# A change to a kernel

A Trainium2 kernel in raw Bass. Each change is traced through the code before it is run; then its result is given, and at the end why.

## The inputs

From the reference program:

~~~python
kernel_name = 'mk_seq_preln_d2_jaxref_r8_ab8d63'
~~~

The reference program's inputs, by name, type and shape:

~~~text
L0_attn_x: float32 [1, 1024, 256]
L0_attn_Wq: float32 [256, 256]
L0_attn_Wk: float32 [256, 256]
L0_attn_Wv: float32 [256, 256]
L0_attn_Wo: float32 [256, 256]
L0_ffn_w_gate_up: float32 [2048, 256]
L0_ffn_w_down: float32 [256, 1024]
L1_attn_wq: float32 [256, 2048]
L1_attn_wk: float32 [256, 512]
L1_attn_wv: float32 [256, 512]
L1_attn_wo: float32 [2048, 256]
L1_ffn_w_fc: float32 [1024, 256]
L1_ffn_w_proj: float32 [256, 1024]
~~~

## The kernel

This version passes the check below. Parts that the changes do not touch are left out, as marked.

~~~python
from contextlib import ExitStack
import concourse.bass as bass
from concourse import mybir
F32 = mybir.dt.float32
F32R = mybir.dt.float32r
F16 = mybir.dt.float16
BF16 = mybir.dt.bfloat16
ALU = mybir.AluOpType
ACT = mybir.ActivationFunctionType
AX = mybir.AxisListType
P = 128
BANK = 512
LN_EPS = 1e-5
BIT_EPS = 1e-6
Q_B = 128.0
MASKED = -1e30
def transformer_program(nc, x_in, wq_a, wk_a, wv_a, wo_a, w_gate_up, w_down,
                        wq_b, wk_b, wv_b, wo_b, w_fc, w_proj, cos_in, sin_in, out):
    T, C = x_in.shape[1], x_in.shape[2]
    NT = T // P
    KC = C // P
    F = w_down.shape[1]
    NF = F // P
    HEAD = 64
    NG = wk_b.shape[1] // HEAD
    NH = wq_b.shape[1] // HEAD
    assert NH == 4 * NG and T == 1024 and C == 256 and F == 1024
    base = (nc.sbuf_base + 31) // 32 * 32
    def sb(name, kb, shape, dt):
        return nc.alloc_sbuf_tensor_at(name, [P] + shape, dt, offset=base + int(kb * 1024))
    x = sb("x", 0, [NT, C], F32)
    xnT_hi = sb("xnT_hi", 8, [KC, T], F32R)
# ... lines 33 to 64 left out
    above = sb("above", 202, [2 * F], F16)
    tern = sb("tern", 56, [2, 2 * F], F16)
    fcT = sb("fcT", 96.5, [NF, KC, P], F16)
    pjT = sb("pjT", 100.5, [KC, NF, P], F16)
    rope_nat = sb("rope_nat", 34, [T], F32)
    cs = sb("cs", 38, [NT, P], F32)
    wv_nat = sb("wv_nat", 42, [KC, NG * HEAD], F32)
    wv_diag = sb("wv_diag", 54, [P], F32)
    wv_hi = sb("wv_hi", 46, [KC, NG * HEAD], F32R)
    wv_lo = sb("wv_lo", 50, [KC, NG * HEAD], F32R)
    v_hi = sb("v_hi", 80, [NT, NG, HEAD + 1], F16)
    v_lo = sb("v_lo", 88.25, [NT, NG * HEAD], F16)
    KQ = 5 * HEAD
    wkq_hi = sb("wkq_hi", 64.5, [KC, KQ], F32R)
    wkq_lo = sb("wkq_lo", 67, [KC, KQ], F32R)
    wo_nat = sb("wo_nat", 69.5, [2, C], F32)
    wo_hi = sb("wo_hi", 71.5, [2, C], F32R)
    wo_lo = sb("wo_lo", 73.5, [2, C], F32R)
    wkq_nat = sb("wkq_nat", 75.5, [KC, KQ], F32)
    t_cos = [sb(f"t_cos{b}", 35 + 1.25 * b, [5, HEAD], F32) for b in range(2)]
    t_sin = [sb(f"t_sin{b}", 124 + 1.25 * b, [5, HEAD], F32) for b in range(2)]
    roped = sb("roped", 112, [NT, 3 * P], F32)
    k_hi = [sb(f"k_hi{b}", 138 + 8 * b, [T], F32R) for b in range(2)]
    k_lo = [sb(f"k_lo{b}", 142 + 8 * b, [T], F32R) for b in range(2)]
    q_hi = [sb(f"q_hi{p}", 154 + 8 * p, [T], F32R) for p in range(2)]
    q_lo = [sb(f"q_lo{p}", 158 + 8 * p, [T], F32R) for p in range(2)]
    probs = [sb(f"probs{b}", 42 + 9 * b, [18 * P], F32) for b in range(2)]
    p16_hi = [sb(f"p16_hi{b}", 186 + 9 * b, [18 * P], F16) for b in range(2)]
    p16_lo = [sb(f"p16_lo{b}", 190.5 + 9 * b, [18 * P], F16) for b in range(2)]
    pT_hi = [sb(f"pT_hi{b}", kb, [18, P], F16) for b, kb in enumerate((26, 30.5, 104.5))]
    pT_lo = [sb(f"pT_lo{b}", kb, [18, P], F16) for b, kb in enumerate((60, 128, 132.5))]
    o32 = [sb(f"o32{b}", kb, [4, HEAD], F32) for b, kb in enumerate((109.5, 110.5, 78, 79))]
    oT_hi = sb("oT_hi", 170, [2, T], F32R)
    oT_lo = sb("oT_lo", 178, [2, T], F32R)
    scratch = [sb(f"scratch{b}", 139 + 0.5 * b, [P], F32) for b in range(5)]
    y = sb("y", 26, [NT, C], F32)
# ... lines 101 to 107 left out
    bit = sb("bit", 164, [11, NT], F32)
    def col(i, n=1):
        return small[:, i:i + n]
    neg_half = col(0)
    abs_sum = col(1, 2)
    gam = col(3, 2)
    thr = col(5, 2)
    nthr = col(7, 2)
    ngam = col(9, 2)
    wv_max = col(11)
    v_inv = col(13)
    v_scale = col(14)
    wv_all = col(15)
    nmax = small[:, 28:36]
    s_nmax = col(20, 2)
    s_scaled = col(22, 2)
    s_sum = col(24, 2)
    s_rec = col(26, 2)
    lrec = small[:, 44:52].rearrange("p (s u) -> p s u", s=2)
    def mean_of(st, i):
        return moments[:, st, 2 * i:2 * i + 1]
    with ExitStack() as ctx:
        PS = ctx.enter_context(nc.psum_tensor("PS", [P, 8 * BANK], F32))
        def bank(b, n=1):
            return PS[:, b * BANK:(b + n) * BANK]
        def two_chunks(b):
            return bank(b, 2).rearrange("p (m n) -> p m n", m=2)[:, :, 0:C]
        def sem(name):
            return ctx.enter_context(nc.semaphore(name))
# ... lines 137 to 169 left out
        above_done, tern_done = sem("above_done"), sem("tern_done")
        ternT_landed = sem("ternT_landed")
        wv_max_done, wv_all_done, v_scale_done = sem("wv_max_done"), sem("wv_all_done"), sem("v_scale_done")
        wv_diag_done, wv_spread_done = sem("wv_diag_done"), sem("wv_spread_done")
        wv_hi_done, wv_lo_done = sem("wv_hi_done"), sem("wv_lo_done")
        v_done, v_hi_done, v_lo_done = sem("v_done"), sem("v_hi_done"), sem("v_lo_done")
        csT_done, cs_kept = sem("csT_done"), sem("cs_kept")
        wkq_hi_done, wkq_split = sem("wkq_hi_done"), sem("wkq_split")
        wo_hi_done, wo_split = sem("wo_hi_done"), sem("wo_split")
        roped_raw, rope_mul, rope_added = sem("roped_raw"), sem("rope_mul"), sem("rope_added")
        qkT_done, qk_hi_done, qk_lo_done = sem("qkT_done"), sem("qk_hi_done"), sem("qk_lo_done")
        scores_done, nmax_done, exp_done = sem("scores_done"), sem("nmax_done"), sem("exp_done")
        p_hi_done, p_lo_done = sem("p_hi_done"), sem("p_lo_done")
# ... lines 183 to 196 left out
        def rows(w):
            return w.rearrange("(c p) n -> p c n", p=P)
        STEPS = 8 * NG
        PV_LAG = 3
        def of_step(G):
            g, n = G // 8, G % 8
            return g, n, n // 4, n % 4
        def blocks(G, part):
            r = G % 4
            return 4 - r if part else 5 + r
        def q_tile(G, part):
            return blocks(G, part) - 1
        def part_cols(G, part):
            n = 2 * blocks(G, 0)
            return slice(n, 18) if part else slice(0, n)
        JOBS = {0: ("q1t0", "q1t1", "r0"), 1: ("r1", "r2", "ot2"), 2: ("r3", "r4", ""), 3: ("ot3", "r5", "r6"),
                4: ("kt0", "wo0", "r7"), 5: ("", "wo1", "kt1"), 6: ("q0t0", "wo2", "q0t1"), 7: ("ot0", "wo3", "ot1")}
        def owner(G, name):
            g = G // 8
            if name[:2] == "wo" or name in ("ot2", "ot3"):
                return g - 1
            return g if name[:2] in ("ot", "q1") else g + 1
        def job(G, slot):
            if not 0 <= G < STEPS:
                return ""
            name = JOBS[G % 8][slot]
            return name if name and 0 <= owner(G, name) < NG else ""
        RING = []
        for G in range(STEPS):
            RING += [(G, job(G, 0))] if job(G, 0) else []
            RING += [(G, "pv")] if G >= PV_LAG else []
            RING += [(G, job(G, slot)) for slot in (1, 2) if job(G, slot)]
        RING += [(STEPS, "pv"), (STEPS + 1, "pv"), (STEPS + 1, "ot2"), (STEPS + 2, "pv"), (STEPS + 2, "ot3")]
        def side_bank(G, name):
            return 6 + RING.index((G, name)) % 2
        def qk_index(G, name):
            gg = owner(G, name)
            return {"q1t": 4 + 6 * gg, "kt": 6 * gg, "q0t": 2 + 6 * gg}[name[:-1]] + int(name[-1])
        HALVES = [slice(0, BANK), slice(BANK, 2 * BANK)]
        V_BANK = [0, 1, 6, 7, 0, 1, 2, 3]
        SCORE_BANK = ((0, 2), (4, 5))
        Q_SCALE = HEAD ** -0.5
        def both_heads(part):
            first, second = SCORE_BANK[part]
            return bank(first, 2 * (second - first)).rearrange("p (a n) -> p a n", a=2)
        def o_cols(oT, m):
            o = oT[:, m // 2, :]
            if m % 2:
                return o.rearrange("p (a n) -> p a n", a=4)[:, 0::3, :]
            return o[:, 2 * P:6 * P].rearrange("p (a n) -> p a n", a=2)
        block = ctx.enter_context(nc.Block())
        @block.sync
        def _(sp):
# ... lines 250 to 264 left out
            def load_wkq(g):
                sp.dma_start(wkq_nat[:, :, 0:HEAD], rows(wk_b)[:, :, g * HEAD:(g + 1) * HEAD]).then_inc(wkq_landed, 16)
                sp.dma_start(wkq_nat[:, :, HEAD:KQ],
                             rows(wq_b)[:, :, 4 * g * HEAD:4 * (g + 1) * HEAD]).then_inc(wkq_landed, 16)
            def load_wo(g):
                sp.dma_start(wo_nat[:], wo_b[2 * g * P:2 * (g + 1) * P, :].rearrange("(c p) n -> p c n", p=P))\
                  .then_inc(wo_landed, 16)
# ... lines 272 to 274 left out
            sp.dma_start(fcT[:].rearrange("p b q n -> p (b q) n"), tern[:, 0, :], transpose=True)\
              .then_inc(ternT_landed, 16)
            sp.dma_start(pjT[:].rearrange("p c i n -> p (c i) n"), tern[:, 1, :], transpose=True)\
              .then_inc(ternT_landed, 16)
            sp.wait_ge(wkq_split, 1)
            load_wkq(1)
            sp.wait_ge(ternT_landed, 32)
            def transpose_hi(G):
                sp.wait_ge(p_hi_done, 2 * G + 2)
                sp.dma_start(pT_hi[G % 3][:], p16_hi[G % 2][:], transpose=True).then_inc(pT_hi_landed[G % 3], 16)
            def transpose_lo(G):
                sp.wait_ge(p_lo_done, 2 * G + 2)
                sp.dma_start(pT_lo[G % 3][:], p16_lo[G % 2][:], transpose=True).then_inc(pT_lo_landed[G % 3], 16)
# ... lines 288 to 317 left out
            def rstd_pair(st, j, eps):
                v = moments[:, st, 4 * j + 1:4 * j + 4:2]
                pool.wait_ge(moments_done, st * NT + 2 * j + 2)
                nc.gpsimd.tensor_scalar(v, v, eps, None, ALU.add).then_inc(var_eps_done, 1)
                pool.wait_ge(var_eps_done, 4 * st + j + 1)
                nc.gpsimd.tensor_tensor(v, v, neg_half.broadcast_to([P, 2]), ALU.pow).then_inc(rstd_done, 1)
# ... lines 324 to 347 left out
            def rstd(st, i, eps):
                v = moments[:, st, 2 * i + 1:2 * i + 2]
                pool.wait_ge(moments_done, st * NT + i + 1)
                nc.gpsimd.tensor_scalar(v, v, eps, None, ALU.add).then_inc(var_eps_done, 1)
                pool.wait_ge(var_eps_done, (st - 1) * NT + i + 1)
                nc.gpsimd.tensor_tensor(v, v, neg_half, ALU.pow).then_inc(rstd_done, 1)
            def h_low(n):
                pool.wait_ge(h_hi_done, n + 1)
                nc.gpsimd.tensor_tensor(hT_lo[:, n, :], h32[:, n % 3, :], hT_hi[:, n, :].bitcast(F32),
                                        ALU.subtract).then_inc(h_lo_done, 1)
# ... lines 358 to 361 left out
            def split_wkq_low(g):
                pool.wait_ge(wkq_hi_done, g + 1)
                nc.gpsimd.tensor_tensor(wkq_lo[:], wkq_nat[:], wkq_hi[:].bitcast(F32),
                                        ALU.subtract).then_inc(wkq_split, 1)
            def split_wo_low(g):
                pool.wait_ge(wo_hi_done, g + 1)
                nc.gpsimd.tensor_tensor(wo_lo[:], wo_nat[:], wo_hi[:].bitcast(F32), ALU.subtract).then_inc(wo_split, 1)
            def rope_add(r):
                t, b = r % NT, r % 2
                pool.wait_ge(rope_mul, r + 1)
                both = [P, 2, HEAD]
                nc.gpsimd.tensor_tensor(roped[:, t, 0:P].rearrange("p (h d) -> p h d", h=2),
                                        t_cos[b][:, 0:1, :].broadcast_to(both),
                                        t_sin[b][:, 0:1, :].broadcast_to(both), ALU.add)
                nc.gpsimd.tensor_tensor(roped[:, t, P:3 * P], t_cos[b][:, 1:5, :].rearrange("p h d -> p (h d)"),
                                        t_sin[b][:, 1:5, :].rearrange("p h d -> p (h d)"),
                                        ALU.add).then_inc(rope_added, 1)
            def p_low(G, part):
                sl = part_cols(G, part)
                cols = slice(sl.start * P, sl.stop * P)
                pool.wait_ge(p_hi_done, 2 * G + part + 1)
                if G >= 2 and part == 0:
                    pool.wait_ge(pT_lo_landed[(G - 2) % 3], 16 * ((G - 2) // 3 + 1))
                nc.gpsimd.tensor_tensor(p16_lo[G % 2][:, cols], probs[G % 2][:, cols], p16_hi[G % 2][:, cols],
                                        ALU.subtract).then_inc(p_lo_done, 1)
# ... lines 387 to 410 left out
            def z_mean(t):
                pool.wait_ge(gelu_done, t + 1)
                nc.gpsimd.tensor_scalar(bit[:, 9, t:t + 1], bit[:, 8, t:t + 1], -1.0 / F, None,
                                        ALU.mult).then_inc(z_mean_done, 1)
            def z_rstd(t):
                v = bit[:, 10, t:t + 1]
                pool.wait_ge(z_squares_done, t + 1)
                nc.gpsimd.tensor_scalar(v, v, 1.0 / F, BIT_EPS, ALU.mult, ALU.add).then_inc(z_var_done, 1)
                pool.wait_ge(z_var_done, t + 1)
                nc.gpsimd.tensor_tensor(v, v, neg_half, ALU.pow).then_inc(z_rstd_done, 1)
# ... lines 421 to 426 left out
        def _(act):
            def x_high(st, hf, c, b):
                act.wait_ge(xT_done, 4 * st + 2 * hf + c + 1)
                dst = (yT_hi if st == 3 else xnT_hi)[:, c, hf * BANK:(hf + 1) * BANK]
                nc.scalar.copy(dst, bank(b)).then_inc(xT_hi_done, 1)
            def w_high(k):
                act.wait_ge(wT_done, k + 1)
                dst = wguT_hi[:, k % 2, (k // 2) * BANK:(k // 2 + 1) * BANK] if k < 8 else wdnT_hi[:, 2 * (k - 8):2 * (k - 7), :]
                src = bank(4 + k % 4) if k < 8 else bank(4 + k % 4).rearrange("p (i n) -> p i n", i=2)
                nc.scalar.copy(dst, src).then_inc(wT_hi_done, 1)
# ... lines 437 to 445 left out
            for m in range(KC):
                act.wait_ge(soft_dve, 2)
                nc.scalar.activation(attn_a[:, m, :], bank(m)[:, 0:C], ACT.Exp,
                                     bias=s_scaled[:, m:m + 1], scale=8 ** -0.5,
                                     accum_out=s_sum[:, m:m + 1]).then_inc(soft_act, 1)
            x_high(0, 1, 1, 7)
            for k in range(3):
# ... lines 453 to 459 left out
            for k in range(5, 8):
                w_high(k)
            nc.scalar.activation(col(61), s_sum[:, 0:1], ACT.Silu)
            for c in range(KC):
                x_high(1, 0, c, 4 + c)
# ... lines 465 to 488 left out
            def split_wkq_high(g):
                act.wait_ge(wkq_landed, 32 * (g + 1))
                if g:
                    act.wait_ge(roped_raw, NT * g)
                nc.scalar.copy(wkq_hi[:], wkq_nat[:]).then_inc(wkq_hi_done, 1)
            def split_wo_high(g):
                act.wait_ge(wo_landed, 16 * (g + 1))
                if g:
                    act.wait_ge(x_added, 8 + 4 * g)
                nc.scalar.copy(wo_hi[:], wo_nat[:]).then_inc(wo_hi_done, 1)
            def v_high(t):
                act.wait_ge(v_done, t + 1)
                act.wait_ge(v_scale_done, 3)
                nc.scalar.activation(v_hi[:, t, :, 0:HEAD], bank(V_BANK[t]).rearrange("p (g d) -> p g d", g=NG),
                                     ACT.Copy, scale=v_scale).then_inc(v_hi_done, 1)
            def qk_high(which, par, half, b, index):
                act.wait_ge(qkT_done, index + 1)
                if which == "k":
                    nc.scalar.copy(k_hi[par][:, HALVES[half]], bank(b)).then_inc(qk_hi_done, 1)
                else:
                    nc.scalar.mul(q_hi[par][:, HALVES[half]], bank(b), Q_SCALE).then_inc(qk_hi_done, 1)
            def oT_high(gg, m, b):
                act.wait_ge(oT_done, 4 * gg + m + 1)
                nc.scalar.copy(o_cols(oT_hi, m), bank(b).rearrange("p (a n) -> p a n", a=2)).then_inc(oT_hi_done, 1)
            def side(G, slot):
                name = job(G, slot)
                if name[:2] in ("q1", "q0"):
                    qk_high("q", int(name[1]), int(name[-1]), side_bank(G, name), qk_index(G, name))
                elif name[:2] == "kt":
                    qk_high("k", owner(G, name) % 2, int(name[-1]), side_bank(G, name), qk_index(G, name))
                elif name[:2] == "ot":
                    oT_high(owner(G, name), int(name[-1]), side_bank(G, name))
            def exp_unit(G, u):
                part, a = u // 2, u % 2
                w = blocks(G, part) * P
                start = part_cols(G, part).start * P + a * w
                act.wait_ge(nmax_done, 2 * G + part + 1)
                if G >= 2 and u == 0:
                    act.wait_ge(p_lo_done, 2 * (G - 2) + 2)
                src = SCORE_BANK[part][a] * BANK
                nc.scalar.activation(probs[G % 2][:, start:start + w], PS[:, src:src + w], ACT.Exp,
                                     bias=nmax[:, 4 * (G % 2) + u:4 * (G % 2) + u + 1]).then_inc(exp_done, 1)
            def p_high(G, part):
                sl = part_cols(G, part)
                cols = slice(sl.start * P, sl.stop * P)
                act.wait_ge(exp_done, 4 * G + 2 * part + 2)
                if G >= 2 and part == 0:
                    act.wait_ge(pT_hi_landed[(G - 2) % 3], 16 * ((G - 2) // 3 + 1))
                nc.scalar.copy(p16_hi[G % 2][:, cols], probs[G % 2][:, cols]).then_inc(p_hi_done, 1)
            split_wkq_high(0)
            for c in range(KC):
                x_high(2, 0, c, c)
            v_high(0)
            v_high(1)
            for c in range(KC):
                x_high(2, 1, c, 2 + c)
            for t in range(2, NT):
                v_high(t)
            qk_high("k", 0, 0, 4, 0)
            qk_high("q", 0, 0, 6, 1)
            qk_high("k", 0, 1, 5, 2)
            qk_high("q", 0, 1, 7, 3)
            split_wkq_high(1)
            for G in range(STEPS):
                g, n, p, r = of_step(G)
                side(G, 0)
                if G:
                    p_high(G - 1, 1)
                exp_unit(G, 0)
                exp_unit(G, 1)
                side(G, 1)
                exp_unit(G, 2)
                exp_unit(G, 3)
# ... lines 562 to 571 left out
            def z_high(t):
                act.wait_ge(zT_done, t + 1)
                nc.scalar.copy(zT_hi[:, t % 2], bank(4, 2).rearrange("p (i n) -> p i n", i=NF)).then_inc(zT_hi_done, 1)
            def gelu_of(t):
                act.wait_ge(fc_done, t + 1)
                if t >= 2:
                    act.wait_ge(z_squares_done, t - 1)
                nc.scalar.activation(gelu[:, t % 2, :], bank(2 * (t % 2), 2), ACT.Gelu, scale=bit[:, 3, t:t + 1],
                                     accum_out=bit[:, 8, t:t + 1]).then_inc(gelu_done, 1)
            def centre(t):
                act.wait_ge(z_mean_done, t + 1)
                if t >= 2:
                    act.wait_ge(zT_done, t - 1)
                nc.scalar.activation(z[:, t % 2, :], gelu[:, t % 2, :], ACT.Identity,
                                     bias=bit[:, 9, t:t + 1]).then_inc(z_centred, 1)
            def squares(t):
                if t:
                    act.wait_ge(z_squares_done, t)
                nc.scalar.activation(square[:], gelu[:, t % 2, :], ACT.Square, bias=bit[:, 9, t:t + 1],
                                     accum_out=bit[:, 10, t:t + 1]).then_inc(z_squares_done, 1)
# ... lines 592 to 607 left out
        def _(dve):
            def tile_moments(st, i):
                nc.vector.bn_stats(stats[:, 6 * i:6 * i + 6], x[:, i, :]).then_inc(stats_done, 1)
                dve.wait_ge(stats_done, st * NT + i + 1)
                nc.vector.bn_aggr(moments[:, st, 2 * i:2 * i + 2], stats[:, 6 * i:6 * i + 6]).then_inc(moments_done, 1)
            def normalise(st, i):
                dve.wait_ge(rstd_done, 4 * st + i // 2 + 1 if st < 2 else NT + i + 1)
                nc.vector.tensor_scalar(xn[:, i, :], x[:, i, :], mean_of(st, i), moments[:, st, 2 * i + 1:2 * i + 2],
                                        ALU.subtract, ALU.mult).then_inc(xn_done, 1)
            def x_low(st, hf, c, b):
                dve.wait_ge(xT_hi_done, 4 * st + 2 * hf + c + 1)
                sl = slice(hf * BANK, (hf + 1) * BANK)
                nc.vector.tensor_tensor(xnT_lo[:, c, sl], bank(b), xnT_hi[:, c, sl].bitcast(F32),
                                        ALU.subtract).then_inc(xT_lo_done, 1)
# ... lines 622 to 630 left out
            def w_low(k):
                dve.wait_ge(wT_hi_done, k + 1)
                if k < 8:
                    sl = slice((k // 2) * BANK, (k // 2 + 1) * BANK)
                    nc.vector.tensor_tensor(wguT_lo[:, k % 2, sl], bank(4 + k % 4), wguT_hi[:, k % 2, sl].bitcast(F32),
                                            ALU.subtract).then_inc(wT_lo_done, 1)
                else:
                    sl = slice(2 * (k - 8), 2 * (k - 7))
                    nc.vector.tensor_tensor(wdnT_lo[:, sl, :], bank(4 + k % 4).rearrange("p (i n) -> p i n", i=2),
                                            wdnT_hi[:, sl, :].bitcast(F32), ALU.subtract).then_inc(wT_lo_done, 1)
# ... lines 641 to 652 left out
            dve.wait_ge(soft_act, 2)
            nc.vector.reciprocal(s_rec, s_sum).then_inc(soft_dve, 1)
            dve.wait_ge(soft_dve, 3)
            for m in range(KC):
# ... lines 657 to 670 left out
            def add_pair(j, b, count):
                nc.vector.tensor_tensor(x[:, 2 * j:2 * j + 2, :], bank(b).rearrange("p (t n) -> p t n", t=2),
                                        x[:, 2 * j:2 * j + 2, :], ALU.add).then_inc(x_added, 1)
                dve.wait_ge(x_added, count)
            def mixed_add(j):
                dve.wait_ge(mixed_done, j + 1)
                add_pair(j, j, j + 1)
            def mixed_moments(j):
                tile_moments(1, 2 * j)
                tile_moments(1, 2 * j + 1)
            def mixed_pair(j):
                mixed_add(j)
                mixed_moments(j)
# ... lines 684 to 696 left out
            def h_tile(n):
                dve.wait_ge(silu_done, n + 1)
                if n >= 3:
                    dve.wait_ge(h_lo_done, n - 2)
                nc.vector.tensor_tensor(h32[:, n % 3, :], silu[:, n % 2, :], bank(2 * (n % 2) + 1),
                                        ALU.mult).then_inc(h_done, 1)
                dve.wait_ge(h_done, n + 1)
                nc.vector.tensor_copy(hT_hi[:, n, :], h32[:, n % 3, :]).then_inc(h_hi_done, 1)
            def add_down(j):
                dve.wait_ge(down_done, j + 1)
                add_pair(j, 4 + j, 4 + j + 1)
            def ternary(m):
                nat = ((wfc_nat, wpj_nat)[m])[:].rearrange("p a b -> p (a b)")
                if m:
                    dve.wait_ge(tern_done, 1)
                nc.vector.tensor_scalar(above[:], nat, thr[:, m:m + 1], None, ALU.is_gt).then_inc(above_done, 1)
                dve.wait_ge(above_done, m + 1)
                nc.vector.scalar_tensor_tensor(out=tern[:, m, :], in0=nat, scalar=nthr[:, m:m + 1], in1=above[:],
                                               op0=ALU.is_lt, op1=ALU.subtract).then_inc(tern_done, 1)
            for n in range(2 * NF):
# ... lines 717 to 747 left out
                if n == 10:
                    dve.wait_ge(wv_hi_done, 1)
                    nc.vector.tensor_tensor(wv_lo[:], wv_nat[:], wv_hi[:].bitcast(F32),
                                            ALU.subtract).then_inc(wv_lo_done, 1)
                if n == 11:
# ... lines 753 to 761 left out
                if n == 15:
                    normalise(2, 1)
                    normalise(2, 2)
                    normalise(2, 3)
            def v_low(t):
                dve.wait_ge(v_hi_done, t + 1)
                nc.vector.scalar_tensor_tensor(out=v_lo[:, t, :].rearrange("p (g d) -> p g d", g=NG),
                                               in0=bank(V_BANK[t]).rearrange("p (g d) -> p g d", g=NG),
                                               scalar=v_scale, in1=v_hi[:, t, :, 0:HEAD], op0=ALU.mult,
                                               op1=ALU.subtract).then_inc(v_lo_done, 1)
            def rope_products(r, b):
                t, d = r % NT, r % 2
                dve.wait_ge(roped_raw, r + 1)
                if r >= 2:
                    dve.wait_ge(rope_added, r - 1)
                heads = [P, 5, HEAD]
                raw = bank(b)[:, 0:KQ].rearrange("p (h d) -> p h d", h=5)
                nc.vector.tensor_tensor(t_cos[d][:], raw, cs[:, t, 0:HEAD].unsqueeze(1).broadcast_to(heads), ALU.mult)
                halves = [P, 5, 2, HEAD // 2]
                turned = bank(b)[:, 0:KQ].rearrange("p (h two d) -> p h two d", h=5, two=2)[:, :, ::-1, :]
                sines = cs[:, t, HEAD:P].rearrange("p (two d) -> p two d", two=2).unsqueeze(1).broadcast_to(halves)
                nc.vector.tensor_tensor(t_sin[d][:].rearrange("p h (two d) -> p h two d", two=2), turned, sines,
                                        ALU.mult).then_inc(rope_mul, 1)
            def qk_low(which, par, half, b, index):
                dve.wait_ge(qk_hi_done, index + 1)
                if which == "k":
                    nc.vector.tensor_tensor(k_lo[par][:, HALVES[half]], bank(b), k_hi[par][:, HALVES[half]].bitcast(F32),
                                            ALU.subtract).then_inc(qk_lo_done, 1)
                else:
                    nc.vector.scalar_tensor_tensor(out=q_lo[par][:, HALVES[half]], in0=bank(b), scalar=Q_SCALE,
                                                   in1=q_hi[par][:, HALVES[half]].bitcast(F32), op0=ALU.mult,
                                                   op1=ALU.subtract).then_inc(qk_lo_done, 1)
            add_down(2)
            tile_moments(2, 4)
# ... lines 796 to 802 left out
            normalise(2, 5)
            normalise(2, 6)
            normalise(2, 7)
            dve.wait_ge(cs_kept, 1)
            rope_products(0, 4)
            rope_products(1, 5)
            v_low(0)
            v_low(1)
            rope_products(2, 4)
            rope_products(3, 5)
            for c in range(KC):
                x_low(2, 1, c, 2 + c)
            v_low(2)
            v_low(3)
            rope_products(4, 4)
            rope_products(5, 5)
            v_low(4)
            v_low(5)
            rope_products(6, 4)
            rope_products(7, 5)
            v_low(6)
            v_low(7)
            qk_low("k", 0, 0, 4, 0)
            qk_low("q", 0, 0, 6, 1)
            qk_low("k", 0, 1, 5, 2)
            qk_low("q", 0, 1, 7, 3)
            def row_max(G, part):
                first = 4 * (G % 2) + 2 * part
                dve.wait_ge(scores_done, 2 * G + part + 1)
                nc.vector.tensor_reduce(nmax[:, first:first + 2], both_heads(part)[:, :, 0:blocks(G, part) * P],
                                        AX.X, ALU.max, negate=True).then_inc(nmax_done, 1)
            def normalise_o(G, b):
                o = bank(b)[:, 0:4 * (HEAD + 1)].rearrange("p (u d) -> p u d", u=4)
                dve.wait_ge(pv_done, G + 1)
                nc.vector.reciprocal(lrec[:, G % 2, :], o[:, :, HEAD]).then_inc(recip_done, 1)
                dve.wait_ge(recip_done, G + 1)
                nc.vector.tensor_tensor(o32[G % 4][:], o[:, :, 0:HEAD],
                                        lrec[:, G % 2, :].unsqueeze(2).broadcast_to([P, 4, HEAD]),
                                        ALU.mult).then_inc(norm_done, 1)
            def oT_low(gg, m, b):
                dve.wait_ge(oT_hi_done, 4 * gg + m + 1)
                nc.vector.tensor_tensor(o_cols(oT_lo, m), bank(b).rearrange("p (a n) -> p a n", a=2),
                                        o_cols(oT_hi, m).bitcast(F32), ALU.subtract).then_inc(oT_lo_done, 1)
            def add_out(count, j, b):
                dve.wait_ge(wo_done, count)
                nc.vector.scalar_tensor_tensor(out=x[:, 2 * j:2 * j + 2, :],
                                               in0=bank(b).rearrange("p (t n) -> p t n", t=2), scalar=v_inv,
                                               in1=x[:, 2 * j:2 * j + 2, :], op0=ALU.mult,
                                               op1=ALU.add).then_inc(x_added, 1)
            def side(G, slot):
                name = job(G, slot)
                if name[:2] in ("q1", "q0"):
                    qk_low("q", int(name[1]), int(name[-1]), side_bank(G, name), qk_index(G, name))
                elif name[:2] == "kt":
                    qk_low("k", owner(G, name) % 2, int(name[-1]), side_bank(G, name), qk_index(G, name))
                elif name[:2] == "ot":
                    oT_low(owner(G, name), int(name[-1]), side_bank(G, name))
                elif name[:2] == "wo":
                    j = int(name[-1])
                    add_out(4 * owner(G, name) + j + 1, j, side_bank(G, name))
                elif name[:1] == "r":
                    rope_products(NT * owner(G, name) + int(name[-1]), side_bank(G, name))
            for G in range(STEPS):
                side(G - 1, 2)
                row_max(G, 0)
                side(G, 0)
                if G >= PV_LAG:
                    normalise_o(G - PV_LAG, side_bank(G, "pv"))
                row_max(G, 1)
                side(G, 1)
            side(STEPS - 1, 2)
            for G in range(STEPS, STEPS + PV_LAG):
                normalise_o(G - PV_LAG, side_bank(G, "pv"))
                if G == STEPS + 1:
                    oT_low(NG - 1, 2, side_bank(G, "ot2"))
                if G == STEPS + 2:
                    oT_low(NG - 1, 3, side_bank(G, "ot3"))
            ADDS = 8 + 4 * (NG - 1)
            steps = [0]
            def step(ins):
                steps[0] += 1
                ins.then_inc(bit_step, 1)
                dve.wait_ge(bit_step, steps[0])
# ... lines 886 to 905 left out
            def y_low(hf):
                for c in range(KC):
                    dve.wait_ge(xT_hi_done, 12 + 2 * hf + c + 1)
                    sl = slice(hf * BANK, (hf + 1) * BANK)
                    nc.vector.scalar_tensor_tensor(out=yT_lo[:, c, sl], in0=bank(4 + 2 * hf + c), scalar=-Q_B,
                                                   in1=yT_hi[:, c, sl], op0=ALU.max,
                                                   op1=ALU.subtract).then_inc(xT_lo_done, 1)
# ... lines 913 to 923 left out
            def z_low(t):
                dve.wait_ge(zT_hi_done, t + 1)
                nc.vector.scalar_tensor_tensor(out=zT_lo[:, t % 2], in0=bank(4, 2).rearrange("p (i n) -> p i n", i=NF),
                                               scalar=-Q_B, in1=zT_hi[:, t % 2], op0=ALU.max,
                                               op1=ALU.subtract).then_inc(zT_lo_done, 1)
            def result(t):
                dve.wait_ge(z_rstd_done, t + 1)
                step(nc.vector.tensor_scalar(bit[:, 7, t:t + 1], bit[:, 5, t:t + 1], bit[:, 10, t:t + 1],
                                             ngam[:, 1:2], ALU.mult, ALU.mult))
                dve.wait_ge(pj_done, t + 1)
                nc.vector.scalar_tensor_tensor(out=x[:, t, :], in0=bank(6 + t % 2)[:, 0:C], scalar=bit[:, 7, t:t + 1],
                                               in1=x[:, t, :], op0=ALU.mult, op1=ALU.add).then_inc(result_done, 1)
# ... lines 936 to 951 left out
        def _(pe):
            def product(dst, pairs):
                for n, (lhsT, rhs) in enumerate(pairs):
                    last = nc.tensor.matmul(dst, lhsT, rhs, start=n == 0, stop=n == len(pairs) - 1)
                return last
            def three(lhs, rhs):
                return [(lhs[0], rhs[0]), (lhs[1], rhs[0]), (lhs[0], rhs[1])]
            def x_transposes(st, hf, first_bank):
                src = y if st == 3 else xn
                for c in range(KC):
                    for q in range(4):
                        i = 4 * hf + q
                        if c == 0 and st == 1:
                            pe.wait_ge(xn_done, NT + i + 1)
                        elif c == 0 and st > 1:
                            pe.wait_ge(y_done if st == 3 else xn_done, (0 if st == 3 else st * NT) + i + 1)
                        last = nc.tensor.transpose(bank(first_bank + 2 * hf + c)[:, q * P:(q + 1) * P],
                                                   src[:, i, c * P:(c + 1) * P], identf[:])
                    last.then_inc(xT_done, 1)
# ... lines 971 to 997 left out
            def chain(dst_bank, lhs, rhs):
                for m in range(KC):
                    product(bank(dst_bank + m)[:, 0:C],
                            [(lhs[:, c, m * P:(m + 1) * P], rhs[:, c, :]) for c in range(KC)]).then_inc(chain_pe, 1)
# ... lines 1002 to 1077 left out
            for n in range(2 * NF):
                gate_up(n)
                if n == 1:
                    x_transposes(1, 1, 4)
                if 3 <= n < 7:
                    w_transposes(5 + n)
# ... lines 1084 to 1102 left out
            down(2)
            x_transposes(2, 0, 0)
            down(3)
            def rope_project(r, b):
                if r % NT == 0:
                    pe.wait_ge(wkq_split, r // NT + 1)
                tok = slice((r % NT) * P, (r % NT + 1) * P)
                product(bank(b)[:, 0:KQ], [pr for c in range(KC) for pr in
                                           three((xnT_hi[:, c, tok], xnT_lo[:, c, tok]),
                                                 (wkq_hi[:, c, :], wkq_lo[:, c, :]))]).then_inc(roped_raw, 1)
            def values(t):
                tok = slice(t * P, (t + 1) * P)
                product(bank(V_BANK[t]), [pr for c in range(KC) for pr in
                                          three((xnT_hi[:, c, tok], xnT_lo[:, c, tok]),
                                                (wv_hi[:, c, :], wv_lo[:, c, :]))]).then_inc(v_done, 1)
            def qk_transposes(which, gg, half, b):
                first = {"k": 0, "q0": P, "q1": 2 * P}[which]
                pe.wait_ge(rope_added, NT * gg + 4 * (half + 1))
                for q in range(4):
                    last = nc.tensor.transpose(bank(b)[:, q * P:(q + 1) * P], roped[:, 4 * half + q, first:first + P],
                                               identf[:])
                last.then_inc(qkT_done, 1)
            pe.wait_ge(xT_lo_done, 10)
            rope_project(0, 4)
            rope_project(1, 5)
            pe.wait_ge(wv_lo_done, 1)
            values(0)
            values(1)
            pe.wait_ge(rope_mul, 1)
            rope_project(2, 4)
            pe.wait_ge(rope_mul, 2)
            rope_project(3, 5)
            x_transposes(2, 1, 0)
            values(2)
            values(3)
            pe.wait_ge(xT_lo_done, 12)
            pe.wait_ge(rope_mul, 3)
            rope_project(4, 4)
            pe.wait_ge(rope_mul, 4)
            rope_project(5, 5)
            pe.wait_ge(v_lo_done, 2)
            values(4)
            values(5)
            pe.wait_ge(rope_mul, 5)
            rope_project(6, 4)
            pe.wait_ge(rope_mul, 6)
            rope_project(7, 5)
            values(6)
            values(7)
            pe.wait_ge(rope_mul, 7)
            qk_transposes("k", 0, 0, 4)
            pe.wait_ge(v_lo_done, 3)
            qk_transposes("q0", 0, 0, 6)
            pe.wait_ge(rope_mul, 8)
            qk_transposes("k", 0, 1, 5)
            pe.wait_ge(v_lo_done, 4)
            qk_transposes("q0", 0, 1, 7)
            pe.wait_ge(v_lo_done, NT)
            pe.wait_ge(masks_ready, 1)
            def scores(G, part):
                g, n, p, r = of_step(G)
                if n == 0 and part == 0:
                    pe.wait_ge(qk_lo_done, 6 * g + 4)
                if n == 4 and part == 0:
                    pe.wait_ge(qk_lo_done, 6 * g + 6)
                if G:
                    pe.wait_ge(exp_done, 4 * (G - 1) + 2 * part + 2)
                i, width = q_tile(G, part), blocks(G, part) * P
                rows_of = (slice(0, HEAD), slice(HEAD, P))
                q_cols = slice(i * P, (i + 1) * P)
                for c0 in range(0, width, BANK):
                    w = min(width - c0, BANK)
                    cols = slice(c0, c0 + max(w, 256))
                    dst = [bank(SCORE_BANK[part][a] + c0 // BANK)[:, 0:max(w, 256)] for a in range(2)]
                    pairs = ((q_hi[p], k_hi[g % 2]), (q_lo[p], k_hi[g % 2]), (q_hi[p], k_lo[g % 2]))
                    for m, (q, k) in enumerate(pairs):
                        if m == 2 and c0 + w == width:
                            for picked, masked in zip(pick_rows, mask_rows):
                                for a in range(2):
                                    nc.tensor.matmul(dst[a][:, w - P:w], picked[rows_of[a], :], masked[rows_of[a], :],
                                                     start=False, stop=False, skip_group_check=True)
                        for a in range(2):
                            last = nc.tensor.matmul(dst[a], q[rows_of[a], q_cols], k[rows_of[a], cols],
                                                    start=m == 0, stop=m == 2)
                last.then_inc(scores_done, 1)
            def pv(G, b):
                g, buf, turn = G // 8, G % 3, G // 3 + 1
                o = bank(b)
                first = True
                for pT, landed in ((pT_hi, pT_hi_landed), (pT_lo, pT_lo_landed)):
                    pe.wait_ge(landed[buf], 16 * turn)
                    for part in range(2):
                        n, c = blocks(G, part), part_cols(G, part).start
                        for a in range(2):
                            u = (2 * part + a) * (HEAD + 1)
                            for j in range(n):
                                p_block = pT[buf][:, c + a * n + j, :]
                                last = nc.tensor.matmul(o[:, u:u + HEAD + 1], p_block, v_hi[:, j, g, :], start=first,
                                                        stop=False, skip_group_check=True)
                                first = False
                                if pT is pT_hi:
                                    nc.tensor.matmul(o[:, u:u + HEAD], p_block, v_lo[:, j, g * HEAD:(g + 1) * HEAD],
                                                     start=False, stop=False, skip_group_check=True)
                last.then_inc(pv_done, 1)
            def o_transposes(gg, m, b):
                pe.wait_ge(norm_done, 8 * gg + 2 * m + 2)
                tiles = sorted((q_tile(G, part), G, part) for G in (8 * gg + 2 * m, 8 * gg + 2 * m + 1)
                               for part in range(2))
                for at, (i, G, part) in enumerate(tiles):
                    o = o32[G % 4][:, 2 * part:2 * part + 2, :].rearrange("p u d -> p (u d)")
                    last = nc.tensor.transpose(bank(b)[:, at * P:(at + 1) * P], o, identf[:])
                last.then_inc(oT_done, 1)
            def out_project(gg, j, b):
                pe.wait_ge(wo_split, gg + 1)
                pe.wait_ge(oT_lo_done, 4 * gg + (3 if gg == NG - 1 and j in (1, 2) else 4))
                for t in (2 * j, 2 * j + 1):
                    tok = slice(t * P, (t + 1) * P)
                    last = product(bank(b)[:, (t % 2) * C:(t % 2 + 1) * C],
                                   [pr for p in range(2) for pr in
                                    three((oT_hi[:, p, tok], oT_lo[:, p, tok]), (wo_hi[:, p, :], wo_lo[:, p, :]))])
                last.then_inc(wo_done, 1)
            def emptied(G, name):
                if name == "pv":
                    pe.wait_ge(norm_done, G - PV_LAG + 1)
                elif name[:2] == "wo":
                    pe.wait_ge(x_added, 8 + 4 * owner(G, name) + int(name[-1]) + 1)
                elif name[:2] == "ot":
                    pe.wait_ge(oT_lo_done, 4 * (owner(G, name) if G < STEPS else NG - 1) + int(name[-1]) + 1)
                elif name[:1] == "r":
                    pe.wait_ge(rope_mul, NT * owner(G, name) + int(name[-1]) + 1)
                else:
                    pe.wait_ge(qk_lo_done, qk_index(G, name) + 1)
            def side(G, name):
                if not name:
                    return
                index = RING.index((G, name))
                if index >= 2:
                    emptied(*RING[index - 2])
                b = side_bank(G, name)
                if name == "pv":
                    pv(G - PV_LAG, b)
                elif name[:2] == "wo":
                    out_project(owner(G, name), int(name[-1]), b)
                elif name[:2] == "ot":
                    o_transposes(owner(G, name) if G < STEPS else NG - 1, int(name[-1]), b)
                elif name[:1] == "r":
                    rope_project(NT * owner(G, name) + int(name[-1]), b)
                else:
                    qk_transposes(name[:-2], owner(G, name), int(name[-1]), b)
            for G in range(STEPS):
                scores(G, 0)
                scores(G, 1)
                side(G, job(G, 0))
                if G >= PV_LAG:
                    side(G, "pv")
                side(G, job(G, 1))
                side(G, job(G, 2))
            side(STEPS, "pv")
            side(STEPS + 1, "pv")
            side(STEPS + 1, "ot2")
            pe.wait_ge(exp_done, 4 * STEPS)
            out_project(NG - 1, 1, 1)
            out_project(NG - 1, 2, 2)
            side(STEPS + 2, "pv")
            side(STEPS + 2, "ot3")
            out_project(NG - 1, 0, 0)
            out_project(NG - 1, 3, 3)
            x_transposes(3, 0, 4)
            def fc(t):
                if t == 0:
                    pe.wait_ge(ternT_landed, 32)
                if t >= 2:
                    pe.wait_ge(gelu_done, t - 1)
                elif t == 1:
                    pe.wait_ge(x_added, 8 + 4 * NG)
                pe.wait_ge(xT_lo_done, 14 if t < 4 else 16)
                tok = slice(t * P, (t + 1) * P)
                for n in range(2):
# ... lines 1281 to 1284 left out
            def z_transposes(t):
                pe.wait_ge(z_done, t + 1)
                if t >= 1:
                    pe.wait_ge(zT_lo_done, t)
                for i in range(NF):
                    last = nc.tensor.transpose(bank(4, 2)[:, i * P:(i + 1) * P], z[:, t % 2, i * P:(i + 1) * P],
                                               identf[:])
                last.then_inc(zT_done, 1)
            def pj(t):
                pe.wait_ge(zT_lo_done, t + 1)
                if t == 0:
                    pe.wait_ge(xT_lo_done, 16)
                if t >= 2:
                    pe.wait_ge(result_done, t - 1)
                product(bank(6 + t % 2)[:, 0:C], [(zT[:, t % 2, i, :], pjT[:, :, i, :])
                                                  for i in range(NF) for zT in (zT_hi, zT_lo)]).then_inc(pj_done, 1)
            fc(0)
            fc(1)
            x_transposes(3, 1, 4)
            for t in range(NT):
                if t + 2 < NT:
# ... lines 1306 to 1310 left out
_INS = ["L0_attn_x", "L0_attn_Wq", "L0_attn_Wk", "L0_attn_Wv", "L0_attn_Wo", "L0_ffn_w_gate_up", "L0_ffn_w_down",
        "L1_attn_wq", "L1_attn_wk", "L1_attn_wv", "L1_attn_wo", "L1_ffn_w_fc", "L1_ffn_w_proj"]
def rope_tables(tokens, head, heads):
    import numpy as np
    freqs = (np.float32(10000.0) ** (-np.arange(0, head, 2, dtype=np.float32) / np.float32(head))).astype(np.float32)
    theta = np.outer(freqs, np.arange(tokens, dtype=np.float32)).astype(np.float32)
    cos = np.cos(theta).astype(np.float32)
    sin = np.sin(theta).astype(np.float32)
    return (np.ascontiguousarray(np.concatenate([cos, cos] * heads)),
            np.ascontiguousarray(np.concatenate([-sin, sin] * heads)))
def kernel(**inputs):
# ... lines 1322 to 1329 left out
    args = [nc.dram_tensor(n, a.shape, _mybir.dt.from_np(a.dtype), kind="ExternalInput").ap() for n, a in arrays.items()]
    out = nc.dram_tensor("out_0", (1, 1024, 256), F32, kind="ExternalOutput").ap()
# ... lines 1332 to 1335 left out
~~~

## The check

Each version is built for the chip and then run in the instruction-level simulator with its race detector on. The run must end, and the outputs must be finite and agree with the reference within bounds. A version can fail by a data race, a semaphore race, a deadlock, NaN or inf, wrong values, a read of memory that it has not written, or a refusal by the build. The simulator fills memory that was never written with NaN and refuses most reads of bytes that still belong to an earlier tile.

## Change 1, to the kernel above

~~~diff
--- before.py
+++ after.py
@@ -71,7 +71,7 @@
     wv_nat = sb("wv_nat", 42, [KC, NG * HEAD], F32)
     wv_diag = sb("wv_diag", 54, [P], F32)
     wv_hi = sb("wv_hi", 46, [KC, NG * HEAD], F32R)
-    wv_lo = sb("wv_lo", 50, [KC, NG * HEAD], F32R)
+    wv_lo = sb("wv_lo", 42, [KC, NG * HEAD], F32R)
     v_hi = sb("v_hi", 80, [NT, NG, HEAD + 1], F16)
     v_lo = sb("v_lo", 88.25, [NT, NG * HEAD], F16)
     KQ = 5 * HEAD
@@ -88,7 +88,7 @@
     k_lo = [sb(f"k_lo{b}", 142 + 8 * b, [T], F32R) for b in range(2)]
     q_hi = [sb(f"q_hi{p}", 154 + 8 * p, [T], F32R) for p in range(2)]
     q_lo = [sb(f"q_lo{p}", 158 + 8 * p, [T], F32R) for p in range(2)]
-    probs = [sb(f"probs{b}", 42 + 9 * b, [18 * P], F32) for b in range(2)]
+    probs = [sb(f"probs{b}", 51 - 9 * b, [18 * P], F32) for b in range(2)]
     p16_hi = [sb(f"p16_hi{b}", 186 + 9 * b, [18 * P], F16) for b in range(2)]
     p16_lo = [sb(f"p16_lo{b}", 190.5 + 9 * b, [18 * P], F16) for b in range(2)]
     pT_hi = [sb(f"pT_hi{b}", kb, [18, P], F16) for b, kb in enumerate((26, 30.5, 104.5))]
@@ -209,17 +209,19 @@
         def part_cols(G, part):
             n = 2 * blocks(G, 0)
             return slice(n, 18) if part else slice(0, n)
+        RAMP_JOBS = {0: ("", "v6", "v7"), 1: ("q1t0", "q1t1", "r0"), 2: ("r1", "r2", ""), 3: ("r3", "r4", ""),
+                     4: ("kt0", "r5", "r6"), 5: ("", "r7", ""), 6: ("kt1", "q0t0", "q0t1"), 7: ("ot0", "", "ot1")}
         JOBS = {0: ("q1t0", "q1t1", "r0"), 1: ("r1", "r2", "ot2"), 2: ("r3", "r4", ""), 3: ("ot3", "r5", "r6"),
                 4: ("kt0", "wo0", "r7"), 5: ("", "wo1", "kt1"), 6: ("q0t0", "wo2", "q0t1"), 7: ("ot0", "wo3", "ot1")}
         def owner(G, name):
             g = G // 8
             if name[:2] == "wo" or name in ("ot2", "ot3"):
                 return g - 1
-            return g if name[:2] in ("ot", "q1") else g + 1
+            return g if name[:2] in ("ot", "q1") or name[:1] == "v" else g + 1
         def job(G, slot):
             if not 0 <= G < STEPS:
                 return ""
-            name = JOBS[G % 8][slot]
+            name = (JOBS if G >= 8 else RAMP_JOBS)[G % 8][slot]
             return name if name and 0 <= owner(G, name) < NG else ""
         RING = []
         for G in range(STEPS):
@@ -233,7 +235,7 @@
             gg = owner(G, name)
             return {"q1t": 4 + 6 * gg, "kt": 6 * gg, "q0t": 2 + 6 * gg}[name[:-1]] + int(name[-1])
         HALVES = [slice(0, BANK), slice(BANK, 2 * BANK)]
-        V_BANK = [0, 1, 6, 7, 0, 1, 2, 3]
+        V_BANK = [0, 1, 6, 3, 0, 7, 6, 7]
         SCORE_BANK = ((0, 2), (4, 5))
         Q_SCALE = HEAD ** -0.5
         def both_heads(part):
@@ -518,6 +520,8 @@
                     qk_high("k", owner(G, name) % 2, int(name[-1]), side_bank(G, name), qk_index(G, name))
                 elif name[:2] == "ot":
                     oT_high(owner(G, name), int(name[-1]), side_bank(G, name))
+                elif name[:1] == "v":
+                    v_high(int(name[-1]))
             def exp_unit(G, u):
                 part, a = u // 2, u % 2
                 w = blocks(G, part) * P
@@ -542,13 +546,17 @@
             v_high(1)
             for c in range(KC):
                 x_high(2, 1, c, 2 + c)
-            for t in range(2, NT):
-                v_high(t)
-            qk_high("k", 0, 0, 4, 0)
-            qk_high("q", 0, 0, 6, 1)
-            qk_high("k", 0, 1, 5, 2)
-            qk_high("q", 0, 1, 7, 3)
+            v_high(2)
+            qk_high("k", 0, 0, 7, 0)
+            qk_high("q", 0, 0, 2, 1)
+            v_high(3)
+            v_high(4)
+            nc.scalar.activation(col(60), s_sum[:, 0:1], ACT.Exp)
+            qk_high("k", 0, 1, 4, 2)
+            qk_high("q", 0, 1, 5, 3)
+            v_high(5)
             split_wkq_high(1)
+            act.wait_ge(ternT_landed, 32)
             for G in range(STEPS):
                 g, n, p, r = of_step(G)
                 side(G, 0)
@@ -809,23 +817,21 @@
             v_low(0)
             v_low(1)
             rope_products(2, 4)
-            rope_products(3, 5)
             for c in range(KC):
                 x_low(2, 1, c, 2 + c)
+            rope_products(3, 5)
             v_low(2)
-            v_low(3)
             rope_products(4, 4)
             rope_products(5, 5)
-            v_low(4)
-            v_low(5)
+            qk_low("k", 0, 0, 7, 0)
+            qk_low("q", 0, 0, 2, 1)
             rope_products(6, 4)
             rope_products(7, 5)
-            v_low(6)
-            v_low(7)
-            qk_low("k", 0, 0, 4, 0)
-            qk_low("q", 0, 0, 6, 1)
-            qk_low("k", 0, 1, 5, 2)
-            qk_low("q", 0, 1, 7, 3)
+            v_low(3)
+            v_low(4)
+            qk_low("k", 0, 1, 4, 2)
+            qk_low("q", 0, 1, 5, 3)
+            v_low(5)
             def row_max(G, part):
                 first = 4 * (G % 2) + 2 * part
                 dve.wait_ge(scores_done, 2 * G + part + 1)
@@ -862,6 +868,8 @@
                     add_out(4 * owner(G, name) + j + 1, j, side_bank(G, name))
                 elif name[:1] == "r":
                     rope_products(NT * owner(G, name) + int(name[-1]), side_bank(G, name))
+                elif name[:1] == "v":
+                    v_low(int(name[-1]))
             for G in range(STEPS):
                 side(G - 1, 2)
                 row_max(G, 0)
@@ -1128,36 +1136,33 @@
             pe.wait_ge(wv_lo_done, 1)
             values(0)
             values(1)
+            x_transposes(2, 1, 0)
             pe.wait_ge(rope_mul, 1)
             rope_project(2, 4)
             pe.wait_ge(rope_mul, 2)
             rope_project(3, 5)
-            x_transposes(2, 1, 0)
             values(2)
-            values(3)
             pe.wait_ge(xT_lo_done, 12)
             pe.wait_ge(rope_mul, 3)
             rope_project(4, 4)
             pe.wait_ge(rope_mul, 4)
             rope_project(5, 5)
-            pe.wait_ge(v_lo_done, 2)
-            values(4)
-            values(5)
+            qk_transposes("k", 0, 0, 7)
+            qk_transposes("q0", 0, 0, 2)
             pe.wait_ge(rope_mul, 5)
             rope_project(6, 4)
             pe.wait_ge(rope_mul, 6)
             rope_project(7, 5)
-            values(6)
-            values(7)
+            values(3)
+            pe.wait_ge(v_lo_done, 1)
+            values(4)
             pe.wait_ge(rope_mul, 7)
-            qk_transposes("k", 0, 0, 4)
-            pe.wait_ge(v_lo_done, 3)
-            qk_transposes("q0", 0, 0, 6)
+            qk_transposes("k", 0, 1, 4)
             pe.wait_ge(rope_mul, 8)
-            qk_transposes("k", 0, 1, 5)
-            pe.wait_ge(v_lo_done, 4)
-            qk_transposes("q0", 0, 1, 7)
-            pe.wait_ge(v_lo_done, NT)
+            qk_transposes("q0", 0, 1, 5)
+            pe.wait_ge(qk_lo_done, 1)
+            values(5)
+            pe.wait_ge(v_lo_done, 5)
             pe.wait_ge(masks_ready, 1)
             def scores(G, part):
                 g, n, p, r = of_step(G)
@@ -1222,7 +1227,9 @@
                                     three((oT_hi[:, p, tok], oT_lo[:, p, tok]), (wo_hi[:, p, :], wo_lo[:, p, :]))])
                 last.then_inc(wo_done, 1)
             def emptied(G, name):
-                if name == "pv":
+                if name[:1] == "v":
+                    pe.wait_ge(v_lo_done, int(name[-1]) + 1)
+                elif name == "pv":
                     pe.wait_ge(norm_done, G - PV_LAG + 1)
                 elif name[:2] == "wo":
                     pe.wait_ge(x_added, 8 + 4 * owner(G, name) + int(name[-1]) + 1)
@@ -1238,8 +1245,12 @@
                 index = RING.index((G, name))
                 if index >= 2:
                     emptied(*RING[index - 2])
+                elif name == "v7":
+                    pe.wait_ge(v_lo_done, 6)
                 b = side_bank(G, name)
-                if name == "pv":
+                if name[:1] == "v":
+                    values(int(name[-1]))
+                elif name == "pv":
                     pv(G - PV_LAG, b)
                 elif name[:2] == "wo":
                     out_project(owner(G, name), int(name[-1]), b)
~~~

### Trace

1. Hunks in order.
 - `wv_lo` moves from 50 to 42 KiB, onto `wv_nat`.
 - `probs` swaps: probs0 at 51, probs1 at 42.
 - `RAMP_JOBS` is added for G < 8 with jobs v6 and v7; `owner` and `job` follow.
 - `V_BANK` becomes [0,1,6,3,0,7,6,7].
 - ScalarE: `side` gains `v_high`; the pre-loop order changes, with a dummy Exp into `col(60)` and a wait `ternT_landed` 32.
 - VectorE: the pre-loop order changes; `side` gains `v_low`.
 - TensorE: pre-loop order, banks 7, 2, 4, 5 for the first q/k transposes, waits on `v_lo_done` 1 and 5 and on `qk_lo_done` 1.
 - `emptied` and PE `side` gain v cases, with a special wait for v7.

2. Sizes. `v_hi` fits between 80 and 88.25 KiB with NG = 8 (8·8·65·2 = 8320 bytes). `wv_nat` is 2·512·4 = 4096 bytes, at 42–46; `wv_hi` 46–50. Is the in-place subtraction legal? `nc.vector.tensor_tensor(wv_lo[:], wv_nat[:], wv_hi[:].bitcast(F32)` reads and writes each element at the same address, in 4-byte types. A two-source op has no 2-port mode by the Trainium skill's VectorE page, so there is no split-halves hazard. ScalarE's read of `wv_nat` is covered by `dve.wait_ge(wv_hi_done, 1)`. The maximum over `wv_nat` sits in unprinted lines; whether it comes before n == 10 cannot be read here.

3. probs1 (9216 bytes, 42–51) now covers `wv_lo` and `wv_hi`. Their last readers are values(6) and values(7), issued by PE at G = 0 after scores(0,1). The first write is exp_unit(1,0), after `nmax_done` 3, hence `scores_done` 3, from scores(1,0), later on PE than values(7). The Trainium skill's TensorE page has MATMULs complete in program order. That write is ordered.

4. probs0 (51–60) covers `wv_diag` and the first half of `tern` (56–64). Its first write is exp_unit(0,0). The DMA transposes read `tern`; both add 16 to `ternT_landed`, and `act.wait_ge(ternT_landed, 32)` stands before the loop. Does that wait hang? SP issues both transposes before its own `wkq_split` wait, and nothing printed makes them need later ScalarE work. `wv_diag` feeds the scale that v_high already waited for through `v_scale_done` 3. Closed for printed tenants.

5. PE pre-loop banks. x_transposes(2,0) uses 0, 1, cleared by `xT_lo_done` 10. rope 0, 1 use 4, 5; values 0, 1 use 0, 1. x_transposes(2,1,0) uses 2 + c, so 2, 3. Its moved position skips two rope waits; do banks 2, 3 still hold an earlier result? The last gate/up pair was consumed into h before down(2) and down(3), which precede it. It also waits `xn_done` up to 24, which VectorE reaches before rope_products(0), so no cycle. values(2) goes to 6; add_down(2) read it before tiles 4 and 5 were normalised.

6. Then `xT_lo_done` 12 frees 2, 3 and supplies tokens from 512 for rope 4, 5. k half 0 goes to bank 7, free since add_down(3), which precedes normalised tiles 6, 7. q half 0 goes to bank 2. Both wait `rope_added` 4. rope 6, 7 follow `rope_mul` 5, 6. values(3) uses bank 3, already free. values(4) uses bank 0 after `v_lo_done` 1. k half 1 on bank 4 follows `rope_mul` 7; q half 1 on bank 5 follows `rope_mul` 8. values(5) on bank 7 follows `qk_lo_done` 1, the low part of k half 0, itself after the high copy.

7. Are the three orders compatible? PE's production after values(2): k0, q0, v3, v4, k1, q1, v5. ScalarE: v_high(2), k0 (7), q0 (2), v3, v4, k1 (4), q1 (5), v5. VectorE: rope 3, v2, rope 4, 5, k0, q0, rope 6, 7, v3, v4, k1, q1, v5. PE needs rope_mul 5, 6 for ropes 6, 7 and VectorE has done them before k0. PE's k0 needs `rope_added` 4 only. VectorE x_low(2,1) comes after rope 2, while PE reaches x_transposes without rope_mul. ScalarE copies it after v_high(1). No cycle. All `v_done`, `qkT_done` counts rise in index order.

8. Loop entry: scores(0,0) writes banks 0–3, scores(0,1) 4, 5. Bank 0 held v4 and 3 held v3: `pe.wait_ge(v_lo_done, 5)`. Bank 2, 4, 5 held q/k: `qk_lo_done` 4 in scores. v5 in bank 7 is not covered by 5. Does v7 overwrite it? `elif name == "v7"` waits `v_lo_done` 6. v6 in bank 6 replaces v2, count 3. Closed.

9. RING: (0,v6) index 0, bank 6; (0,v7) 1, bank 7; both equal `V_BANK`. (1,q1t0) index 2 waits `v_lo_done` 7, (1,q1t1) waits 8. VectorE gives v6 at side(0,1) and v7 at side(0,2) on entry to G = 1. ScalarE's slot 2 call is in unprinted lines, but q0t1 and ot1 already need it. pv(0) at G = 3 therefore follows all of v_hi and v_lo. `"pv"` does not match `name[:1] == "v"`.

10. The first eight steps hold 18 side jobs instead of 16, so later bank parity is unchanged. Indices: q1t 4, 5; kt0 6 (G4), kt1 7 (G6), q0t 8, 9 (G6), increasing. r0..r7 run G1..G5. r0 stays behind q1t1, so `roped` is not overwritten early. scores(4) needs 6, scores(8) needs 10: both met. From G = 8, `JOBS` supplies ot2, ot3 and wo with owner 0. The last trips are unchanged: G = 63 uses probs1, now at 42–51. Late tenants are in left-out declarations, though the printed tail depends on pT_lo of G = 63, which follows p_low's read of probs1.

11. kt1 at G6 slot 0 follows r7 at G5 slot 1. It needs `rope_added` 16. On ScalarE side(6,0) precedes p_high(5,1). If GpSimd ran p_low(5,1) before adding r7, this would be a cycle. The GpSimd loop is left out, so its placement is not known. VectorE finishes r7 at the end of G5, which allows an add inside that step. kt0 at G4 after r3 at G3 slot 0 has the same shape. Open, without evidence of failure.

12. The next wkq split waits `roped_raw` 16 at an unprinted step; r7 depends on r6's products, with no ScalarE exp of a later step. A later arrival alone makes no cycle there.

13. Dummy Exp: `col(60)` lies below the already used `col(61)`, and `s_sum` was written long before. Each sum is of 256 terms at most 1. Exp would be inf above about 88, into a column that nothing printed reads. That needs nearly flat scores; the input scale is not shown. Low risk.

14. Weighing: no certain fault is found. Remaining risks, in order: the unprinted GpSimd placement of the rope adds (deadlock), an unprinted tenant or late reader of 42–60 KiB, and the dummy Exp. The riskiest new access is probs0 over `tern`, closed by `act.wait_ge(ternT_landed, 32)`; next is v7 in bank 7, closed by `pe.wait_ge(v_lo_done, 6)`. The forecast is a pass.

Verdict before the run: it passes the check (chance of passing: 77 in 100).

### Result

The version passed the check. It also gave the right result on a Trainium2 chip.

## Why change 1 passed

A near version failed with a data race:

~~~text
RaceCondition: Single-core race (core 0)
WRITE(probs0_116) without proper synchronization with prior op READ(wv_hi_93) which is PE instruction #708, but this WRITE is only synchronized with PE instructions through #690.
Prior Instruction I-4983 :  PE Matmult out=[dt.float32@PS_set+3584:[[4096, 128], [1, 512]]] in=[dt.float32r@wv_hi_93_set:[[1024, 128], [1, 512]], dt.float32r@xnT_lo_51_set+896:[[2048, 128], [1, 128]]] start_tensor_calc=False stop_tensor_calc=False tile_size=(128, 128) tile_position=(0, 0) 
[cut]
~~~

From that version to this one:

~~~diff
--- before.py
+++ after.py
@@ -72,5 +72,5 @@
     wv_diag = sb("wv_diag", 54, [P], F32)
     wv_hi = sb("wv_hi", 46, [KC, NG * HEAD], F32R)
-    wv_lo = sb("wv_lo", 50, [KC, NG * HEAD], F32R)
+    wv_lo = sb("wv_lo", 42, [KC, NG * HEAD], F32R)
     v_hi = sb("v_hi", 80, [NT, NG, HEAD + 1], F16)
     v_lo = sb("v_lo", 88.25, [NT, NG * HEAD], F16)
@@ -89,5 +89,5 @@
     q_hi = [sb(f"q_hi{p}", 154 + 8 * p, [T], F32R) for p in range(2)]
     q_lo = [sb(f"q_lo{p}", 158 + 8 * p, [T], F32R) for p in range(2)]
-    probs = [sb(f"probs{b}", 42 + 9 * b, [18 * P], F32) for b in range(2)]
+    probs = [sb(f"probs{b}", 51 - 9 * b, [18 * P], F32) for b in range(2)]
     p16_hi = [sb(f"p16_hi{b}", 186 + 9 * b, [18 * P], F16) for b in range(2)]
     p16_lo = [sb(f"p16_lo{b}", 190.5 + 9 * b, [18 * P], F16) for b in range(2)]
@@ -210,5 +210,5 @@
             n = 2 * blocks(G, 0)
             return slice(n, 18) if part else slice(0, n)
-        RAMP_JOBS = {0: ("", "v6", "v7"), 1: ("r0", "q1t0", "q1t1"), 2: ("r1", "r2", ""), 3: ("r3", "r4", ""),
+        RAMP_JOBS = {0: ("", "v6", "v7"), 1: ("q1t0", "q1t1", "r0"), 2: ("r1", "r2", ""), 3: ("r3", "r4", ""),
                      4: ("kt0", "r5", "r6"), 5: ("", "r7", ""), 6: ("kt1", "q0t0", "q0t1"), 7: ("ot0", "", "ot1")}
         JOBS = {0: ("q1t0", "q1t1", "r0"), 1: ("r1", "r2", "ot2"), 2: ("r3", "r4", ""), 3: ("ot3", "r5", "r6"),
@@ -557,4 +557,5 @@
             v_high(5)
             split_wkq_high(1)
+            act.wait_ge(ternT_landed, 32)
             for G in range(STEPS):
                 g, n, p, r = of_step(G)
~~~

The easiest break is where `values(6)` and `values(7)` still read `wv_hi` (46 to 50 KiB) in step G = 0, after `scores(0, 1)` on TensorE. In the near version probs0 lay at 42 to 51 KiB. `exp_unit(0, 1)` writes 44.5 to 47 KiB of it after waiting only on `nmax_done`, which reaches back to scores. The message names that pair: a write of `probs0_116` against a Matmult reading `wv_hi_93`, with output at `PS_set+3584`, which is bank 7, and tokens from 896. That is `values(7)`, PE instruction #708, while the write is synchronised only through #690.

Now `51 - 9 * b` puts probs1 there. Its first write, `exp_unit(1, 0)`, waits `act.wait_ge(nmax_done, 2 * G + part + 1)`, value 3, hence `scores_done` 3, which TensorE issues after `values(7)`. The Trainium skill's TensorE page states that MATMULs complete in program order.

Beside the swap the diff holds three changes. One is in `RAMP_JOBS`: r0 now stands behind q1t0 and q1t1, so `roped` is not overwritten early (step 10). probs0 at 51 to 60 KiB would overlap the old `wv_lo` (50 to 54), so that moves to 42. It also reaches `tern` in step 0, which `act.wait_ge(ternT_landed, 32)` guards. The swap without them: not run. In the passing kernel before the change, all `values` came before `scores(0, 0)`, which protected the old layout.

The deciding rule, that reused bytes need an ordered last read, comes from the message.

The trace in hindsight. The forecast was right. Step 3 decided it: it took the last readers of `wv_hi` and `wv_lo` at G = 0 and followed the first probs1 write through `nmax_done` 3 to `scores_done` 3. Step 4 closed the other half, probs0 over `tern`. The result settles the open doubts of steps 2, 11 and 13 in the simulator and in the one chip run: the unprinted maximum over `wv_nat`, the unprinted GpSimd placement of the rope adds, and the dummy Exp. Steps 2, 9, 10 and 11 leaned on left-out lines and said so.

To carry over. When readers of a buffer are moved later, into a loop, check every tensor that reuses its bytes: the first write must be ordered after the last moved read, for example by a wait on that read itself or, on TensorE, on a later matmul. When two reused buffers swap addresses, repeat this for the tenants of both ranges.
